# Moving the last first-layer normalisation's moment and root steps from VectorE to GpSimd, and reordering GpSimd's setup at the start of the second pass

A Trainium2 kernel in raw Bass, reviewed for correctness before it was run.

## The reference

~~~python
import numpy as np
import jax
import jax.numpy as jnp
def _softmax(x, axis=-1):
    return jax.nn.softmax(x, axis=axis)
def _gelu(x):
    return jax.nn.gelu(x, approximate=True)
def _silu(x):
    return jax.nn.silu(x)
def _sigmoid(x):
    return jax.nn.sigmoid(x)
def _layernorm(x, axis=-1, eps=1e-05):
    m = jnp.mean(x, axis=axis, keepdims=True)
    v = jnp.var(x, axis=axis, keepdims=True)
    return (x - m) / jnp.sqrt(v + eps)
def _scatter_add(tgt, idx, src, axis=0):
    return tgt.at[idx].add(src)
def _segment_sum(src, seg, n):
    return jax.ops.segment_sum(src, seg, n)
kernel_name = 'mk_adj_resnorm_d2_adj_r2_8fed75'
def setup_inputs(seed: int=0):
    np.random.seed(seed)
    _w = jnp.asarray
    def _rec_inputs():
        import jax
        import jax.numpy as jnp
        _gk = jax.random.key(seed)
        x = -0.0005207 + 1.001 * jax.random.normal(jax.random.fold_in(_gk, 1), (8192, 128), jnp.float32)
        _a = jax.random.bernoulli(jax.random.fold_in(_gk, 2), 0.000976562, (8192, 8192))
        _a = jnp.logical_or(_a, jnp.eye(8192, dtype=bool))
        _af = _a.astype(jnp.float32)
        _af = _af * jax.random.uniform(jax.random.fold_in(_gk, 3), (8192, 8192), jnp.float32, 0.05, 1)
        adj = _af
        return (x, adj)
    x, adj = _rec_inputs()
    def _L0_gnn_setup():
        import jax, jax.numpy as jnp
        import numpy as np
        IN_DIM = 128
        OUT_DIM = 128
        N = 8192
        key = jax.random.key(seed)
        k_x, k_adj, k_w, k_b = jax.random.split(key, 4)
        x = jax.random.normal(k_x, (N, IN_DIM), dtype=jnp.float32)
        adj = jax.random.uniform(k_adj, (N, N), dtype=jnp.float32)
        bound = 1.0 / np.sqrt(2 * IN_DIM)
        W = jax.random.uniform(k_w, (OUT_DIM, 2 * IN_DIM), dtype=jnp.float32, minval=-bound, maxval=bound)
        b = jax.random.uniform(k_b, (OUT_DIM,), dtype=jnp.float32, minval=-bound, maxval=bound)
        return {'x': x, 'adj': adj, 'W': W, 'b': b}
    _L0_gnn_all = _L0_gnn_setup()
    _L0_gnn_in = {k: v for k, v in _L0_gnn_all.items() if k in ('W', 'b')}
    del _L0_gnn_all
    def _L1_gnn_setup():
        import jax, jax.numpy as jnp
        import numpy as np
        ALPHA = 0.1
        N, F = (8192, 128)
        key = jax.random.key(seed)
        k1, k2, k3 = jax.random.split(key, 3)
        x = jax.random.normal(k1, (N, F), dtype=jnp.float32)
        adj = jax.random.uniform(k2, (N, N), dtype=jnp.float32)
        h = jax.random.normal(k3, (N, F), dtype=jnp.float32)
        return {'x': x, 'adj': adj, 'h': h}
    _L1_gnn_all = _L1_gnn_setup()
    _L1_gnn_in = {k: v for k, v in _L1_gnn_all.items() if k in ('h',)}
    del _L1_gnn_all
    return {'x': x, 'adj': adj, 'L0_gnn_W': _L0_gnn_in['W'], 'L0_gnn_b': _L0_gnn_in['b'], 'L1_gnn_h': _L1_gnn_in['h']}
def reference(x, adj, L0_gnn_W, L0_gnn_b, L1_gnn_h):
    import jax
    import jax.numpy as jnp
    def _L0_gnn_ref(x, adj, W, b):
        import jax, jax.numpy as jnp
        import numpy as np
        IN_DIM = 128
        OUT_DIM = 128
        N = 8192
        h_N = jnp.matmul(adj, x)
        h_cat = jnp.concatenate([x, h_N], axis=-1)
        out = jnp.maximum(jnp.einsum('nd,od->no', h_cat, W) + b, 0.0)
        return out
    def _L1_gnn_ref(x, adj, h):
        import jax, jax.numpy as jnp
        import numpy as np
        ALPHA = 0.1
        N, F = (8192, 128)
        return (1.0 - ALPHA) * (adj @ x) + ALPHA * h
    x = _layernorm(x + _L0_gnn_ref(x, adj, L0_gnn_W, L0_gnn_b), axis=-1)
    x = _layernorm(x + _L1_gnn_ref(x, adj, L1_gnn_h), axis=-1)
    return x
_drawn_inputs = setup_inputs
def setup_inputs(seed=0):
    import zlib
    import numpy as np
    out = dict(_drawn_inputs(seed))
    spreads = {}
    factors = {}
    for name, (base, spread) in spreads.items():
        noise = np.random.default_rng([zlib.crc32(name.encode()), seed]).standard_normal(out[name].shape)
        drawn = base * np.exp(spread * noise) if base else spread * noise
        out[name] = jnp.asarray(drawn.astype(out[name].dtype))
    for name, factor in factors.items():
        out[name] = (out[name] * factor).astype(out[name].dtype)
    return out
~~~

## The kernel before

This version passed the check below.

~~~python
from contextlib import ExitStack
import concourse.bass as bass
from concourse import mybir
F32 = mybir.dt.float32
F32R = mybir.dt.float32r
ALU = mybir.AluOpType
ACT = mybir.ActivationFunctionType
P = 128
NODES = 8192
FEAT = 128
GROUP = 512
GROUPS = NODES // GROUP
SUPERS = 8
PER_SUPER = GROUPS // SUPERS
LAG = GROUPS // 2
LAG_SUPER = SUPERS // 2
BLOCKS = GROUP // P
TILES = GROUPS
UNIT = 2 * GROUP
RAW_SLOTS = 4
SPLIT_SLOTS = 4
CHUNKS = 4
EPS = 1e-5
ALPHA = 0.1
CHAIN = 12
def second_pass_tiles(sup):
    return list(range((sup + LAG_SUPER if sup < LAG_SUPER else sup) * PER_SUPER, TILES))
class Body:
    def __init__(self, layer, sup, n, prev):
        self.layer, self.sup, self.n, self.prev = layer, sup, n, prev
        first = sup * PER_SUPER
        self.shared, self.extra = [], []
        if layer == 0:
            self.g = n
            own = list(range(first, TILES))
            self.shared = list(range(first))
            if sup < LAG_SUPER:
                self.base = n * (2 * TILES)
                self.stores = n
            else:
                self.extra = list(range(first - LAG, first))
                self.base = n * (2 * TILES + 2 * LAG) + (-LAG * 2 * LAG)
                self.stores = n * 2 + -LAG
        else:
            self.g = n - GROUPS
            own = second_pass_tiles(sup)
            before = PASS1_UNITS + sum(PER_SUPER * 2 * len(second_pass_tiles(s)) for s in range(sup))
            self.base = n * (2 * len(own)) + (before - (GROUPS + first) * 2 * len(own))
        self.tiles = ([("own", j) for j in own[:-2]] + [("shared", j) for j in self.shared[:-2]]
                      + [("extra", j) for j in self.extra] + [("shared", j) for j in self.shared[-2:]]
                      + [("own", j) for j in own[-2:]])
        self.units = 2 * len(self.tiles)
        self.after_extra = self.units - 8
        self.after_shared = self.units - 4
        self.late = layer == 1 and sup > 0
        if layer == 1:
            self.first2 = (self.base - PASS1_UNITS) // 2
    def slot(self, t):
        return t % RAW_SLOTS if self.layer == 0 else RING[(self.first2 + t) % len(RING)]
    def loaded(self, t):
        if self.layer == 0:
            return self.base * (16 // (2 * RAW_SLOTS)) + 16 * (t // RAW_SLOTS + 2)
        rounds = (self.first2 + t) // len(RING) + 1
        if self.slot(t) >= RAW_SLOTS:
            return 16 * rounds
        return 16 * (1 + PASS1_UNITS // (2 * RAW_SLOTS) + rounds)
PASS1_UNITS = GROUPS * 2 * TILES + (GROUPS - LAG) * 2 * LAG
PARTIAL_STORES = GROUPS + (GROUPS - LAG)
UNITS = PASS1_UNITS + sum(PER_SUPER * 2 * len(second_pass_tiles(s)) for s in range(SUPERS))
RING = [4, 5, 6, 7, 8, 9, 0, 1, 10, 2, 3]
DEPTH = 4
def turns(eng, run, last_apart=False):
    for n in range(PER_SUPER):
        run(Body(0, 0, n, 0 if n else None))
    for sup in range(1, SUPERS - 1 if last_apart else SUPERS):
        with eng.Fori(sup * PER_SUPER, (sup + 1) * PER_SUPER) as n:
            run(Body(0, sup, n, 0))
    if last_apart:
        for n in range(GROUPS - PER_SUPER, GROUPS):
            run(Body(0, SUPERS - 1, n, 0))
    for n in range(GROUPS, 2 * GROUPS):
        run(Body(1, (n - GROUPS) // PER_SUPER, n, 1 if n > GROUPS else 0))
def positive(value):
    return not isinstance(value, int) or value > 0
def resnorm_kernel(nc, xp, xt, at, w, bias, ht, out, partial):
    ctx = ExitStack()
    with ctx:
        def sb(name, shape, dt=F32):
            return ctx.enter_context(nc.sbuf_tensor(name, shape, dt))
        def sem(name):
            return ctx.enter_context(nc.semaphore(name))
        y1 = sb("y1", [P, NODES], F32R)
        y2 = sb("y2", [P, NODES], F32R)
        y1f, y2f = (t[:, :].bitcast(F32) for t in (y1, y2))
        raw = sb("raw", [P, RAW_SLOTS, 2 * UNIT])
        a1 = sb("a1", [P, SPLIT_SLOTS, UNIT], F32R)
        a2 = sb("a2", [P, SPLIT_SLOTS, UNIT], F32R)
        a1f = a1[:, :, :].bitcast(F32)
        wt = sb("wt", [P, 2, FEAT])
        biasb = sb("biasb", [P, FEAT])
        side = sb("side", [P, GROUP])
        ident = side[:, :P]
        hT = sb("hT", [P, GROUP])
        sumT = sb("sumT", [P, GROUP])
        part = sb("part", [P, GROUP])
        xs = sb("xs", [P, GROUP])
        res = sb("res", [P, GROUP])
        nrm = sb("nrm", [P, GROUP])
        stats = sb("stats", [P, BLOCKS, 6])
        small = sb("small", [P, 15, BLOCKS])
        (msum, mdif, m2, nmean, within, half, between, var, root, inv, square, term, factor, rstd, shift) = (
            small[:, k, :] for k in range(15))
        with nc.sbuf_tensor("xparts", [P, GROUPS, 2, GROUP], F32R) as xparts:
            pass
        spare = sb("spare", [P, GROUPS // 2, 2 * UNIT])
        parts_in = [spare[:, GROUPS // 2 - 1, k * GROUP:(k + 1) * GROUP] for k in range(DEPTH)]
        xf = xparts[:, :, :, :].bitcast(F32)
        xflat = xf.rearrange("p g h c -> p (g h c)")
        acc = ctx.enter_context(nc.psum_tensor("acc", [P, 2 * GROUP], F32))
        acc2 = ctx.enter_context(nc.psum_tensor("acc2", [P, GROUP], F32))
        acc1 = ctx.enter_context(nc.psum_tensor("acc1", [P, GROUP], F32))
        z = ctx.enter_context(nc.psum_tensor("z", [P, GROUP], F32))
        const_loaded = sem("const_loaded")
        ident_zero = sem("ident_zero")
        ident_ready = sem("ident_ready")
        slot_loaded = [sem(f"slot_loaded{k}") for k in range(len(RING))]
        x1_ready = sem("x1_ready")
        x2_ready = sem("x2_ready")
        a1_ready = sem("a1_ready")
        a2_ready = sem("a2_ready")
        units_used = sem("units_used")
        xt_loaded = sem("xt_loaded")
        h_loaded = sem("h_loaded")
        xs_ready = sem("xs_ready")
        sum0_ready = sem("sum0_ready")
        sum1_ready = sem("sum1_ready")
        z_ready = sem("z_ready")
        chain = sem("chain")
        biased = sem("biased")
        root_ready = sem("root_ready")
        norm_ready = sem("norm_ready")
        y1_ready = sem("y1_ready")
        y2_ready = sem("y2_ready")
        part_ready = sem("part_ready")
        part_stored = sem("part_stored")
        part_loaded = [sem(f"part_loaded{k}") for k in range(DEPTH)]
        mid_loaded = sem("mid_loaded")
        mid_added = sem("mid_added")
        mid_ready = sem("mid_ready")
        out_stored = [sem(f"out_stored{k}") for k in range(DEPTH)]
        last_stored = sem("last_stored")
        block = ctx.enter_context(nc.Block())
        def half_of(slot, half_):
            cols = slice(half_ * UNIT, (half_ + 1) * UNIT)
            return raw[:, slot, cols] if slot < RAW_SLOTS else spare[:, slot - RAW_SLOTS, cols]
        def norm_buffer(n):
            return (res, nrm, hT, part)[n % DEPTH]
        def moment_steps(eng, n):
            def step3():
                eng.wait_ge(chain, n * CHAIN + 2)
                eng.tensor_tensor(msum, stats[:, :, 1], stats[:, :, 4], ALU.add)
                eng.tensor_tensor(mdif, stats[:, :, 1], stats[:, :, 4], ALU.subtract)
                eng.tensor_tensor(m2, stats[:, :, 2], stats[:, :, 5], ALU.add).then_inc(chain, 1)
            def step4():
                eng.wait_ge(chain, n * CHAIN + 3)
                eng.tensor_scalar(nmean, msum, -0.5, None, ALU.mult)
                eng.tensor_scalar(within, m2, 1.0 / FEAT, EPS, ALU.mult, ALU.add)
                eng.tensor_scalar(half, mdif, 0.5, None, ALU.mult).then_inc(chain, 1)
            def step5():
                eng.wait_ge(chain, n * CHAIN + 4)
                eng.tensor_tensor(between, half, half, ALU.mult).then_inc(chain, 1)
            def step6():
                eng.wait_ge(chain, n * CHAIN + 5)
                eng.tensor_tensor(var, within, between, ALU.add).then_inc(chain, 1)
            return [step3, step4, step5, step6]
        def root_steps(eng, n):
            def step8():
                eng.wait_ge(chain, n * CHAIN + 7)
                eng.tensor_tensor(square, inv, inv, ALU.mult).then_inc(chain, 1)
            def step9():
                eng.wait_ge(chain, n * CHAIN + 8)
                eng.tensor_tensor(term, square, var, ALU.mult).then_inc(chain, 1)
            def step10():
                eng.wait_ge(chain, n * CHAIN + 9)
                eng.tensor_scalar(factor, term, -0.5, 1.5, ALU.mult, ALU.add).then_inc(chain, 1)
            def step11():
                eng.wait_ge(chain, n * CHAIN + 10)
                eng.tensor_tensor(rstd, factor, inv, ALU.mult).then_inc(chain, 1)
            def step12():
                eng.wait_ge(chain, n * CHAIN + 11)
                eng.tensor_tensor(shift, nmean, rstd, ALU.mult).then_inc(chain, 1)
            return [step8, step9, step10, step11, step12]
        def chunk(tile, c, part_):
            return tile[:, c * (GROUPS // CHUNKS):(c + 1) * (GROUPS // CHUNKS), part_, :]
        def blocks(tile):
            return tile[:, :].rearrange("p (b f) -> p b f", b=BLOCKS)
        @block.sync
        def _(sp):
            for c in range(CHUNKS):
                sp.dma_start(raw[:, c, :], xp[c]).then_inc(slot_loaded[c], 16)
            ahead = [(g - GROUPS, j) for g in range(GROUPS, 2 * GROUPS)
                     for _, j in Body(1, (g - GROUPS) // PER_SUPER, g, 1).tiles]
            def second_pass_load(i):
                slot = RING[i % len(RING)]
                if i >= len(RING):
                    sp.wait_ge(a2_ready, PASS1_UNITS + 2 * (i - len(RING)) + 2)
                elif slot < RAW_SLOTS:
                    sp.wait_ge(a2_ready, PASS1_UNITS - 2 * (RAW_SLOTS - slot) + 2)
                else:
                    done = last_turn.tiles.index(("shared", 2 * (slot - RAW_SLOTS) + 1))
                    sp.wait_ge(units_used, last_turn.base + 2 * done + 2)
                tile = at[ahead[i][0], ahead[i][1]]
                place = raw[:, slot, :] if slot < RAW_SLOTS else spare[:, slot - RAW_SLOTS, :]
                sp.dma_start(place, tile).then_inc(slot_loaded[slot], 16)
            last_turn = Body(0, SUPERS - 1, GROUPS - 1, 0)
            early = RING.index(0)
            def turn(b):
                if b.layer == 1:
                    for t in range(len(b.tiles)):
                        if b.first2 + t >= early:
                            second_pass_load(b.first2 + t)
                    return
                for t, (kind, j) in enumerate(b.tiles):
                    tile = at[b.n + -LAG, j] if kind == "extra" else at[b.g, j]
                    sp.lower_val(tile.offset * 4)
                    if isinstance(b.n, int) and b.n == 0 and t < RAW_SLOTS:
                        sp.wait_ge(x2_ready, t + 1)
                    else:
                        sp.wait_ge(a2_ready, b.base + (2 * t - 2 * RAW_SLOTS + 2))
                    sp.dma_start(raw[:, b.slot(t), :], tile).then_inc(slot_loaded[b.slot(t)], 16)
                    if isinstance(b.n, int) and b.n == GROUPS - 1 and t >= 7 and t % 2 == 1 and (t - 7) // 2 < early:
                        second_pass_load((t - 7) // 2)
            turns(sp, turn, last_apart=True)
            for n in (2 * GROUPS - 2, 2 * GROUPS - 1):
                sp.wait_ge(norm_ready, n + 1)
                sp.dma_start(out[n - GROUPS], blocks(norm_buffer(n))).then_inc(last_stored, 16)
            sp.wait_ge(last_stored, 2 * 16)
        @block.scalar
        def _(act):
            for c in range(CHUNKS):
                act.wait_ge(slot_loaded[c], 16)
                act.activation(chunk(xparts, c, 0), raw[:, c, :].rearrange("p (g c) -> p g c", g=GROUPS // CHUNKS),
                               ACT.Copy).then_inc(x1_ready, 1)
            def sum0_out(n):
                act.activation(sumT[:, :], acc[:, bass.ds(n % 2 * GROUP, GROUP)], ACT.Copy).then_inc(sum0_ready, 1)
            def root_step(n):
                act.wait_ge(chain, n * CHAIN + 6)
                act.activation(root, var, ACT.Sqrt).then_inc(root_ready, 1)
            def norm_step(n, layer, halves=(0, 1)):
                for half_ in halves:
                    if half_ == 0:
                        act.wait_ge(chain, n * CHAIN + CHAIN)
                        if layer == 0 and positive(n):
                            act.wait_ge(y2_ready, n)
                    before, after = (res, nrm) if layer == 0 else (norm_buffer(n), norm_buffer(n))
                    for k in range(half_ * BLOCKS // 2, (half_ + 1) * BLOCKS // 2):
                        last = act.activation(blocks(after)[:, k, :], blocks(before)[:, k, :], ACT.Identity,
                                              bias=shift[:, k:k + 1], scale=rstd[:, k:k + 1])
                if halves[-1] == 1:
                    last.then_inc(norm_ready, 1)
            def y1_step(n):
                act.wait_ge(norm_ready, n + 1)
                act.activation(y1[:, bass.ds(n * GROUP, GROUP)], nrm[:, :], ACT.Copy).then_inc(y1_ready, 1)
            def turn(b):
                prev = b.n + -1
                for u in range(b.units):
                    if u % 2 == 0:
                        act.wait_ge(slot_loaded[b.slot(u // 2)], b.loaded(u // 2))
                    if not (isinstance(b.n, int) and b.n == 0 and u < SPLIT_SLOTS):
                        act.wait_ge(units_used, b.base + (u - SPLIT_SLOTS + 1))
                    act.activation(a1[:, u % SPLIT_SLOTS, :], half_of(b.slot(u // 2), u % 2),
                                   ACT.Copy).then_inc(a1_ready, 1)
                    if u == 2 and b.prev == 0:
                        act.wait_ge(units_used, b.base)
                        if positive(prev):
                            act.wait_ge(z_ready, prev)
                        sum0_out(prev)
                    if b.shared and not b.extra and u == b.after_shared + 2:
                        act.wait_ge(units_used, b.base + b.after_shared)
                        act.wait_ge(part_stored, b.stores * 16)
                        act.activation(part[:, :], acc1[:, :], ACT.Copy).then_inc(part_ready, 1)
                    if b.prev == 0:
                        if u == (13 if b.layer == 0 else 8):
                            root_step(prev)
                        for half_ in range(2):
                            if u == (18 if b.layer == 0 else 10) + half_:
                                norm_step(prev, 0, halves=(half_,))
                        if u == (20 if b.layer == 0 else 11):
                            y1_step(prev)
                    if b.late:
                        if u == 1:
                            root_step(b.n + -2)
                        for half_ in range(2):
                            if u == min(3 + half_, b.units - 1):
                                norm_step(b.n + -2, 1, halves=(half_,))
            turns(act, turn)
            root_step(2 * GROUPS - 2)
            norm_step(2 * GROUPS - 2, 1)
            root_step(2 * GROUPS - 1)
        @block.vector
        def _(dve):
            for c in range(CHUNKS):
                dve.wait_ge(x1_ready, c + 1)
                dve.tensor_tensor(chunk(xparts, c, 1), raw[:, c, :].rearrange("p (g c) -> p g c", g=GROUPS // CHUNKS),
                                  chunk(xf, c, 0), ALU.subtract).then_inc(x2_ready, 1)
            def sum1_out(n):
                dve.wait_ge(part_loaded[n % DEPTH], (n - GROUPS) // DEPTH * 16 + 16)
                dve.tensor_tensor(sumT[:, :], acc[:, bass.ds(n % 2 * GROUP, GROUP)], parts_in[n % DEPTH],
                                  ALU.add).then_inc(sum1_ready, 1)
            def steps(n, layer, late=False, hurry=False):
                def done(ins):
                    ins.then_inc(chain, 1)
                def bias_step():
                    if positive(n):
                        dve.wait_ge(norm_ready, n)
                    dve.wait_ge(const_loaded, 32)
                    dve.wait_ge(z_ready, n + 1)
                    dve.tensor_tensor(blocks(res), blocks(z), biasb[:, :].unsqueeze(1).broadcast_to([P, BLOCKS, FEAT]),
                                      ALU.add).then_inc(biased, 1)
                def step1():
                    dve.wait_ge(xs_ready, n + 1)
                    if layer == 0:
                        dve.wait_ge(biased, n + 1)
                        done(dve.scalar_tensor_tensor(res[:, :], res[:, :], 0.0, xs[:, :], ALU.max, ALU.add))
                    else:
                        dve.wait_ge(chain, n * CHAIN)
                        if n - GROUPS < DEPTH:
                            dve.wait_ge(y2_ready, GROUPS)
                            dve.wait_ge(part_stored, PARTIAL_STORES * 16)
                        else:
                            dve.wait_ge(out_stored[n % DEPTH], (n - GROUPS) // DEPTH * 16)
                        dve.wait_ge(z_ready, n + 1)
                        done(dve.scalar_tensor_tensor(norm_buffer(n)[:, :], z[:, :], 1.0 - ALPHA, xs[:, :], ALU.mult, ALU.add))
                def step2():
                    dve.wait_ge(chain, n * CHAIN + 1)
                    source = res if layer == 0 else norm_buffer(n)
                    for k in range(BLOCKS):
                        last = dve.bn_stats(stats[:, k, :], blocks(source)[:, k, :])
                    done(last)
                def split_step():
                    dve.wait_ge(y1_ready, n + 1)
                    at_n = bass.ds(n * GROUP, GROUP)
                    dve.tensor_tensor(y2[:, at_n], nrm[:, :], y1f[:, at_n], ALU.subtract).then_inc(y2_ready, 1)
                def step7():
                    dve.wait_ge(root_ready, n + 1)
                    done(dve.reciprocal(inv, root))
                if hurry:
                    return ([(4, bias_step), (5, step1), (6, step2)] + list(zip((7, 7, 7, 7), moment_steps(dve, n)))
                            + [(9, step7)] + list(zip((9, 9, 9, 9, 9), root_steps(dve, n))) + [(12, split_step)])
                if layer == 0:
                    return ([(7, bias_step), (8, step1), (9, step2)] + list(zip((10, 11, 11, 12), moment_steps(dve, n)))
                            + [(14, step7)] + list(zip((15, 15, 16, 16, 17), root_steps(dve, n))) + [(21, split_step)])
                return [(1, step7)] if late else [(3, step1), (4, step2)]
            def turn(b):
                prev = b.n + -1
                todo = steps(prev, b.prev, hurry=b.layer == 1 and b.prev == 0) if b.prev is not None else []
                if b.late:
                    todo = steps(b.n + -2, 1, late=True) + todo
                for u in range(b.units):
                    dve.wait_ge(a1_ready, b.base + (u + 1))
                    dve.tensor_tensor(a2[:, u % SPLIT_SLOTS, :],
                                      half_of(b.slot(u // 2), u % 2),
                                      a1f[:, u % SPLIT_SLOTS, :], ALU.subtract).then_inc(a2_ready, 1)
                    for when, step in todo:
                        if min(when, b.units - 1) == u:
                            step()
                    if u == 1 and b.prev == 1:
                        dve.wait_ge(units_used, b.base)
                        dve.wait_ge(z_ready, prev)
                        sum1_out(prev)
                    if b.extra and u == b.after_extra + 1:
                        dve.wait_ge(units_used, b.base + b.after_extra)
                        dve.wait_ge(mid_loaded, (b.n - LAG) * 16 + 16)
                        dve.tensor_tensor(part[:, :], acc2[:, :], part[:, :], ALU.add).then_inc(mid_added, 1)
                    if b.extra and u == b.after_extra + 2:
                        dve.wait_ge(mid_added, b.n - (LAG - 1))
                        dve.wait_ge(h_loaded, b.n * 32 + (16 - LAG * 32))
                        dve.scalar_tensor_tensor(part[:, :], hT[:, :], ALPHA / (1.0 - ALPHA), part[:, :],
                                                 ALU.mult, ALU.add).then_inc(mid_ready, 1)
                    if b.extra and u == b.after_shared + 2:
                        dve.wait_ge(units_used, b.base + b.after_shared)
                        dve.wait_ge(h_loaded, b.n * 32 + (32 - LAG * 32))
                        dve.wait_ge(part_stored, b.stores * 16 + 16)
                        dve.scalar_tensor_tensor(part[:, :], hT[:, :], ALPHA / (1.0 - ALPHA), acc1[:, :],
                                                 ALU.mult, ALU.add).then_inc(part_ready, 1)
            turns(dve, turn)
            dve.wait_ge(units_used, UNITS)
            dve.wait_ge(z_ready, 2 * GROUPS - 1)
            sum1_out(2 * GROUPS - 1)
            n = 2 * GROUPS - 1
            for _, step in steps(n - 1, 1, late=True):
                step()
            for step in root_steps(dve, n - 1):
                step()
            for _, step in steps(n, 1):
                step()
            for step in moment_steps(dve, n):
                step()
            for _, step in steps(n, 1, late=True):
                step()
            for step in root_steps(dve, n):
                step()
            dve.wait_ge(chain, n * CHAIN + CHAIN)
            for k in range(BLOCKS):
                rows = blocks(norm_buffer(n))[:, k, :]
                last = dve.tensor_scalar(rows, rows, rstd[:, k:k + 1], shift[:, k:k + 1], ALU.mult, ALU.add)
            last.then_inc(norm_ready, 1)
        @block.tensor
        def _(pe):
            def x_parts(step):
                cols = slice(step % BLOCKS * FEAT, (step % BLOCKS + 1) * FEAT)
                return xparts[:, step // BLOCKS, 0, cols], xparts[:, step // BLOCKS, 1, cols]
            def y_parts(step):
                cols = slice(step * FEAT, (step + 1) * FEAT)
                return y1[:, cols], y2[:, cols]
            def three(dst, parts, slot, half_, first, last):
                w1, w2 = parts
                cols = slice(half_ * GROUP, (half_ + 1) * GROUP)
                pe.matmul(dst, w1, a1[:, slot, cols], start=first, stop=False)
                pe.matmul(dst, w2, a1[:, slot, cols], start=False, stop=False)
                return pe.matmul(dst, w1, a2[:, slot, cols], start=False, stop=last)
            def epilogue(n, layer):
                if layer == 0:
                    pe.wait_ge(const_loaded, 32)
                    pe.wait_ge(xt_loaded, n * 16 + 16)
                    pe.wait_ge(sum0_ready, n + 1)
                    for k in range(BLOCKS):
                        rows = slice(k * P, (k + 1) * P)
                        pe.matmul(z[:, rows], side[:, rows], wt[:, 0, :], start=True, stop=False)
                        last = pe.matmul(z[:, rows], sumT[:, rows], wt[:, 1, :], start=False, stop=True)
                else:
                    pe.wait_ge(ident_ready, 1)
                    pe.wait_ge(sum1_ready, n - (GROUPS - 1))
                    for k in range(BLOCKS):
                        rows = slice(k * P, (k + 1) * P)
                        last = pe.transpose(z[:, rows], sumT[:, rows], ident)
                last.then_inc(z_ready, 1)
            def turn(b):
                own = acc[:, bass.ds(b.n % 2 * GROUP, GROUP)]
                for t, (kind, j) in enumerate(b.tiles):
                    if isinstance(b.n, int) and b.n == 0 and j % (TILES // CHUNKS) == 0:
                        pe.wait_ge(x2_ready, j // (TILES // CHUNKS) + 1)
                    if kind == "shared" and j == b.shared[0]:
                        pe.wait_ge(y2_ready, b.shared[-1])
                        pe.wait_ge(part_ready, b.n - 1)
                    if kind == "shared" and j == b.shared[-1]:
                        pe.wait_ge(y2_ready, len(b.shared))
                    if b.layer == 1 and isinstance(b.n, int):
                        if t == 0:
                            pe.wait_ge(y2_ready, GROUPS - 1)
                        if j == GROUPS - 1:
                            pe.wait_ge(y2_ready, GROUPS)
                    for half_ in range(2):
                        u = 2 * t + half_
                        slot = u % SPLIT_SLOTS
                        pe.wait_ge(a2_ready, b.base + (u + 1))
                        for s in range(2):
                            step = j * BLOCKS + 2 * half_ + s
                            sub = (half_, s)
                            if kind == "extra":
                                last = three(acc2[:, :], y_parts(step), slot, s,
                                             (j, sub) == (b.extra[0], (0, 0)), (j, sub) == (b.extra[-1], (1, 1)))
                                continue
                            last = three(own, x_parts(step) if b.layer == 0 else y_parts(step), slot, s,
                                         (t, sub) == (0, (0, 0)), (t, sub) == (len(b.tiles) - 1, (1, 1)))
                            if kind == "shared":
                                last = three(acc1[:, :], y_parts(step), slot, s,
                                             (j, sub) == (b.shared[0], (0, 0)), (j, sub) == (b.shared[-1], (1, 1)))
                        last.then_inc(units_used, 1)
                    if b.prev == 1 - t:
                        epilogue(b.n + -1, b.prev)
            turns(pe, turn)
            pe.wait_ge(chain, (2 * GROUPS - 2) * CHAIN + 1)
            epilogue(2 * GROUPS - 1, 1)
        @block.gpsimd
        def _(pool):
            pool.dma_start(wt[:, :, :], w).then_inc(const_loaded, 16)
            pool.dma_start(biasb[:, :], bias).then_inc(const_loaded, 16)
            pool.memset(part[:, :], 0.0).then_inc(part_ready, 1)
            pool.wait_ge(part_ready, 1)
            for g in range(PER_SUPER):
                pool.dma_start(partial[g], part[:, :]).then_inc(part_stored, 16)
            pool.wait_ge(x2_ready, CHUNKS)
            def turn(b):
                first = isinstance(b.n, int) and b.n == 0
                at_g = bass.ds(b.g * GROUP, GROUP)
                if b.layer == 0:
                    if not first:
                        pool.wait_ge(z_ready, b.n)
                    pool.dma_start(side[:, :], xt[:, at_g]).then_inc(xt_loaded, 16)
                    if b.extra:
                        pool.dma_start(hT[:, :], ht[:, bass.ds(b.n * GROUP + -LAG * GROUP, GROUP)]).then_inc(h_loaded, 16)
                        pool.wait_ge(part_stored, b.stores * 16)
                        pool.dma_start(part[:, :], partial[b.n + -LAG]).then_inc(mid_loaded, 16)
                        pool.wait_ge(mid_ready, b.n - (LAG - 1))
                    if not first:
                        pool.wait_ge(chain, b.n * CHAIN + (1 - CHAIN))
                    pool.tensor_tensor(xs[:, :], xflat[:, bass.ds(b.g * (2 * GROUP), GROUP)],
                                       xflat[:, bass.ds(b.g * (2 * GROUP) + GROUP, GROUP)], ALU.add).then_inc(xs_ready, 1)
                    if b.extra:
                        pool.dma_start(partial[b.n + -LAG], part[:, :]).then_inc(part_stored, 16)
                        pool.dma_start(hT[:, :], ht[:, at_g]).then_inc(h_loaded, 16)
                    if b.shared:
                        pool.wait_ge(part_ready, b.n)
                        pool.dma_start(partial[b.g], part[:, :]).then_inc(part_stored, 16)
                else:
                    if b.late:
                        for step in root_steps(pool, b.n - 2):
                            step()
                    if isinstance(b.n, int) and b.n == GROUPS:
                        pool.wait_ge(z_ready, GROUPS)
                        pool.memset(ident, 0.0).then_inc(ident_zero, 1)
                        pool.wait_ge(ident_zero, 1)
                        pool.affine_select(out=ident, in_=ident, compare_op=ALU.not_equal, fill=1.0,
                                           base=0, pattern=[[-1, P]], channel_multiplier=1).then_inc(ident_ready, 1)
                        pool.wait_ge(part_stored, PARTIAL_STORES * 16)
                        pool.wait_ge(units_used, PASS1_UNITS)
                        for n in range(GROUPS, GROUPS + DEPTH - 1):
                            load_part(n)
                    else:
                        pool.wait_ge(sum1_ready, b.n - GROUPS)
                    if b.n + DEPTH - 1 < 2 * GROUPS:
                        load_part(b.n + DEPTH - 1)
                    if b.prev == 1:
                        for step in moment_steps(pool, b.n - 1):
                            step()
                    pool.wait_ge(chain, b.n * CHAIN + (1 - CHAIN))
                    if isinstance(b.n, int) and b.n == GROUPS:
                        pool.wait_ge(y2_ready, GROUPS)
                    pool.tensor_tensor(xs[:, :], y1f[:, at_g], y2f[:, at_g], ALU.add).then_inc(xs_ready, 1)
                    if b.late:
                        store(b.n - 2)
            def load_part(n):
                pool.dma_start(parts_in[n % DEPTH], partial[n - GROUPS]).then_inc(part_loaded[n % DEPTH], 16)
            def store(n):
                pool.wait_ge(norm_ready, n + 1)
                pool.dma_start(out[n - GROUPS], blocks(norm_buffer(n))).then_inc(out_stored[n % DEPTH], 16)
            turns(pool, turn)
            for n in range(2 * GROUPS - DEPTH, 2 * GROUPS):
                pool.wait_ge(out_stored[n % DEPTH], (GROUPS // DEPTH - (n >= 2 * GROUPS - 2)) * 16)
def kernel(x, adj, L0_gnn_W, L0_gnn_b, L1_gnn_h):
    import numpy as np
    import concourse.bacc as bacc
    from concourse.bass_utils import run_bass_kernel_spmd
    x, adj, w, b, h = (np.asarray(a) for a in (x, adj, L0_gnn_W, L0_gnn_b, L1_gnn_h))
    c = np.ascontiguousarray
    arrays = {
        "xp": c(x.reshape(CHUNKS, -1, P, FEAT).transpose(0, 2, 1, 3)).reshape(CHUNKS, P, -1),
        "xt": c(x.T),
        "ht": c(h.T),
        "at": c(adj.reshape(GROUPS, GROUP, TILES, BLOCKS, P).transpose(0, 2, 4, 3, 1)).reshape(
            GROUPS, TILES, P, BLOCKS * GROUP),
        "w": c(w.reshape(FEAT, 2, FEAT).transpose(2, 1, 0)),
        "bias": c(np.broadcast_to(b, (P, FEAT))),
    }
    nc = bacc.Bacc("TRN2", target_bir_lowering=False, num_devices=1)
    ins = {k: nc.dram_tensor(k, a.shape, mybir.dt.from_np(a.dtype), kind="ExternalInput").ap()
           for k, a in arrays.items()}
    out = nc.dram_tensor("out", (NODES, FEAT), F32, kind="ExternalOutput").ap()
    partial = nc.dram_tensor("partial", (GROUPS, P, GROUP), F32).ap()
    resnorm_kernel(nc, ins["xp"], ins["xt"], ins["at"], ins["w"], ins["bias"], ins["ht"],
                   out.rearrange("(g b p) f -> g p b f", g=GROUPS, b=BLOCKS), partial)
    r = run_bass_kernel_spmd(nc, [arrays], core_ids=[0])
    return r.results[0]["out"]
~~~

## The change

At the start of the second pass, VectorE both splits adjacency tiles and runs the whole layer-norm chain for group 15, on which the last tile of that turn depends. The change leaves bias, residual, `bn_stats`, the reciprocal and the y split on VectorE, and gives the small moment and Newton-root arithmetic to GpSimd, as groups 16 to 29 already do. GpSimd's turn 16 is reordered so that the partial-sum loads are issued first, then the identity is built, then the chain steps run. A wait on `xs_ready` covers the region that the loads overwrite.

~~~diff
--- before.py
+++ after.py
@@ -344,10 +344,9 @@
                 def step7():
                     dve.wait_ge(root_ready, n + 1)
                     done(dve.reciprocal(inv, root))
                 if hurry:
-                    return ([(4, bias_step), (5, step1), (6, step2)] + list(zip((7, 7, 7, 7), moment_steps(dve, n)))
-                            + [(9, step7)] + list(zip((9, 9, 9, 9, 9), root_steps(dve, n))) + [(12, split_step)])
+                    return [(4, bias_step), (5, step1), (6, step2), (9, step7), (12, split_step)]
                 if layer == 0:
                     return ([(7, bias_step), (8, step1), (9, step2)] + list(zip((10, 11, 11, 12), moment_steps(dve, n)))
                             + [(14, step7)] + list(zip((15, 15, 16, 16, 17), root_steps(dve, n))) + [(21, split_step)])
                 return [(1, step7)] if late else [(3, step1), (4, step2)]
@@ -507,23 +506,27 @@
                     if b.late:
                         for step in root_steps(pool, b.n - 2):
                             step()
                     if isinstance(b.n, int) and b.n == GROUPS:
-                        pool.wait_ge(z_ready, GROUPS)
-                        pool.memset(ident, 0.0).then_inc(ident_zero, 1)
-                        pool.wait_ge(ident_zero, 1)
-                        pool.affine_select(out=ident, in_=ident, compare_op=ALU.not_equal, fill=1.0,
-                                           base=0, pattern=[[-1, P]], channel_multiplier=1).then_inc(ident_ready, 1)
                         pool.wait_ge(part_stored, PARTIAL_STORES * 16)
                         pool.wait_ge(units_used, PASS1_UNITS)
+                        pool.wait_ge(xs_ready, GROUPS)
                         for n in range(GROUPS, GROUPS + DEPTH - 1):
                             load_part(n)
                     else:
                         pool.wait_ge(sum1_ready, b.n - GROUPS)
                     if b.n + DEPTH - 1 < 2 * GROUPS:
                         load_part(b.n + DEPTH - 1)
-                    if b.prev == 1:
-                        for step in moment_steps(pool, b.n - 1):
+                    if b.n == GROUPS:
+                        pool.wait_ge(z_ready, GROUPS)
+                        pool.memset(ident, 0.0).then_inc(ident_zero, 1)
+                        pool.wait_ge(ident_zero, 1)
+                        pool.affine_select(out=ident, in_=ident, compare_op=ALU.not_equal, fill=1.0,
+                                           base=0, pattern=[[-1, P]], channel_multiplier=1).then_inc(ident_ready, 1)
+                    for step in moment_steps(pool, b.n - 1):
+                        step()
+                    if b.n == GROUPS:
+                        for step in root_steps(pool, b.n - 1):
                             step()
                     pool.wait_ge(chain, b.n * CHAIN + (1 - CHAIN))
                     if isinstance(b.n, int) and b.n == GROUPS:
                         pool.wait_ge(y2_ready, GROUPS)
~~~

## The check

The check is the build for the chip, then a run in the instruction-level simulator with its race detector on. The run must end, and the outputs must be finite and agree with the reference within bounds. The ways it can end:

A. it passes
B. a data race: two accesses to the same memory (SBUF, PSUM or DRAM) that nothing orders, a PSUM bank conflict among them
C. a semaphore race: a wait that different increments can meet, or an increment or clear that is not ordered with a wait and can change what the wait sees
D. deadlock or hang: instructions wait on each other for ever, whether the build finds the cycle, the simulator stops, or the run times out
E. NaN or inf turns up in an output or on the way
F. wrong values: finite, but they differ from the reference by more than the check allows
G. a read of memory that was never written or still holds another tile's data, or an access out of bounds
H. the build refuses the kernel: no space, an operand or instruction that the hardware rules do not allow, or a check of the builder such as low-precision accumulation
I. the chip stops the program with an error

## The review, before the run

**Chain counts, group 15 (CHAIN = 12, base 180).** DVE step1 raises `chain` to 181 and step2 raises it to 182. GpSimd step3 waits 182, and steps 3–6 reach 186.

ACT `root_step(15)` waits 186 and raises `root_ready` to 16. DVE step7 waits 16 and raises `chain` to 187. GpSimd steps 8–12 wait 187 to 191 and reach 192. `norm_step(15)` waits 192, and DVE step1 of group 16 also waits `n * CHAIN` = 192.

Each of the twelve increments happens once. Each change of engine passes through a wait, so no wait can be met by a stray increment. Groups 16 to 29 already used this DVE/GpSimd alternation. `if b.prev == 1` was dropped, which adds only b.n = 16; later turns are unchanged.

**Deadlock, turn 16 (8 tiles, 16 units).**
- GpSimd first waits `part_stored` 24·16. The stores are 2 initial, 14 shared and 8 extra, which make 24, all issued by turn 15.
- `units_used >= PASS1_UNITS` is met at the end of PE's first pass. `xs_ready >= 16` is met by GpSimd's own add in turn 15.
- `z_ready >= 16` comes from PE after t = 1. That needs `sum0_out(15)` at ACT u = 2, which needs nothing from GpSimd's turn 16.
- Steps 3–6 need DVE u = 6. ACT then blocks at u = 8 for 186, which GpSimd supplies without ACT.
- DVE step7 at u = 9 needs ACT's u = 9 copy, which follows `root_step`. That copy needs `units_used` base + 6, so only PE units 0–5.
- ACT blocks at u = 10 for 192, and DVE has already passed u = 9.
- PE needs `y2_ready` 16 only at j = 15, which is t = 7 (u = 14). `split_step` runs at DVE u = 12, after `y1_step` at ACT u = 11. There is no cycle.

**Small buffers.**
- `msum`, `mdif`, `m2`, `nmean`, `within`, `half`, `between`, `square`, `term` and `factor` were last touched by DVE for group 14. GpSimd's wait for 182 follows all of that.
- `var`: ACT's read for group 14 precedes DVE step7(14) through `root_ready`, and so precedes 182.
- `rstd` and `shift`: ACT `norm_step(14)` reads them. DVE `bias_step(15)` waits `norm_ready >= 15` before step1, and the `root_ready` path orders it again.
- `stats` and `inv` are rewritten by DVE for group 16 only after it waits for 192, so GpSimd's reads are finished.
- Group 16's GpSimd writes of `rstd` and `shift` come after ACT `root_step(16)`, which follows `norm_step(15)` on ACT.

**Least trusted place: the earlier `load_part`.** `parts_in` is spare slot 7, which lies over `xparts` groups 14 and 15. GpSimd's own `xs` add for group 15 reads group 15 there, and the DMA is asynchronous.

Formerly the `ident_zero` wait drained that add before the loads. With the identity moved below, that cover is gone, but `pool.wait_ge(xs_ready, GROUPS)` replaces it exactly, as the 16th increment is that add's own completion. PE's last reads of tiles 14 and 15 are covered by `units_used`. The DRAM `partial` rows are covered by `part_stored`. Nothing in the load needed the `z_ready` wait. Adjacency loads use spare slots 0–6 only.

**Identity.** `ident` is `side[:, :P]`. The memset still follows `z_ready >= 16`, after PE has read `side` for group 15. `ident_zero` still orders the select. PE needs `ident_ready` only in turn 17.

**`xs`.** The overwrite for group 16 waits `chain >= 181` and `y2_ready >= 16`, as before.

**Build and numerics.** The second pass is unrolled, so `b.n == GROUPS` compares integers. The same operations on the same SBUF slices already run on GpSimd for later groups, and none touches PSUM, which the Trainium skill's PSUM page says GpSimd cannot reach. `reciprocal` stays on DVE and `Sqrt` on ACT. The formulas are unchanged, and every value is written before it is read.

A 0.94, B 0.025, C 0.008, D 0.012, E 0.002, F 0.005, G 0.003, H 0.004, I 0.001

Forecast: A.

## The result

The version passed the check.

## An earlier try

An earlier version of this change failed with a data race:

~~~text
RaceCondition: Single-core race (core 0)
WRITE(spare) without proper synchronization with prior op READ(xparts) which is Pool instruction #85, but this WRITE is only synchronized with Pool instructions through #78. The current op is SDMA packets on SWDGE queue 0 (qPoolDynamic) engines 0,1,2,3,4,5,6,7,8,9,10,11,12,13,14,15 (#68 on engine 0).
Prior Instruction I-12031 :  PL TensorTensor out=[dt.float32@xs_set:[[512, 128], [1, 512]]] in=[dt.float32@xparts_set:R[Pool_tmp_12036][[16384, 128], [1, 512]], dt.float32@xparts_set:R[Pool_tmp_12042][[16384, 128], [1, 512]]] op=AluOpType.add  update:S[xs_ready]++1
Current Instruction I-12058 :  PL DMACopy out=[dt.float32@spare_set+15360:[[16384, 128], [1, 512]]] in=[dt.float32@partial_set+131072:[[512, 128], [1, 512]]] queue=qPoolDynamic mode=Copy oob_is_err=True cce_op=AluOpType.bypass single_packet=False ant_dge_precooked=False  update:S[part_loaded2]+=16
~~~

From that version to this one:

~~~diff
--- before.py
+++ after.py
@@ -509,6 +509,7 @@
                     if isinstance(b.n, int) and b.n == GROUPS:
                         pool.wait_ge(part_stored, PARTIAL_STORES * 16)
                         pool.wait_ge(units_used, PASS1_UNITS)
+                        pool.wait_ge(xs_ready, GROUPS)
                         for n in range(GROUPS, GROUPS + DEPTH - 1):
                             load_part(n)
                     else:
~~~

## Which parts matter

Each of these was run through the same check:

- the change without its part at lines 348 to 349 (from `return ([(4, bias_step), (5, step1), (6, step2)] + list(zip((7, 7, 7, `) of the kernel before: failed with a data race ("RaceCondition: Single-core race (core 0) / WRITE(small) without proper synchronization with prior op WRITE(small) which is DVE instruction #998, but this WRITE is only synchronized with DVE instructions through #996. / Prior Instruction I-5832 : DVE TensorTensor wait:S[chain]>=182 out=[dt.float32@small_set:[[60, 128], [1, 4]]] in=[dt.float32@stats_set+1:[[24, 128], [6, 4]], dt.float32@stats_set+4:[[24, 128], [6, 4]]] op=AluOpType.add ")
- the change without its part at lines 511 to 518 (from `pool.wait_ge(z_ready, GROUPS)`) of the kernel before: failed with a data race ("RaceCondition: Single-core race (core 0) / WRITE(side) without proper synchronization with prior op WRITE(side) which is Pool instruction #91, but this WRITE is only synchronized with Pool instructions through #89. / Prior Instruction I-12057 :  PL TensorScalarAffineSelect out=[dt.float32@side_set:[[512, 128], [1, 128]]] in=[R[Pool_val_1065353216_12058], dt.float32@side_set:[[512, 128], [1, 128]]] base=0 pattern=[[-1, 128]] channel_multiplier=1 compare_op=AluOpType.not_equal fill_value=nan  update:S[ident_ready]++1")
- the change without its part at lines 524 to 525 (from `if b.prev == 1:`) of the kernel before: deadlocked ("DeadlockException: Deadlock detected! / simulate(): machine quiescent with 54 timeline(s) still parked — deadlock: /   core 0 I-10500: parked on DeviceAcquire { device: Engine { engine: PE, component: WAIT_STAGE }, role: OTHER, parts: DeviceParts { mask: 65535, mode: 0 } }")

## Why

The riskiest place is the loads into `parts_in`. `spare` row slot 7 starts at element 14336. `parts_in[2]` and `parts_in[3]` therefore start at 15360 and 15872, which is where `xparts` group 15 lies (15·1024). GpSimd's last `xs` add of the first pass reads exactly that.

Before the change, `pool.wait_ge(ident_zero, 1)` stood between the add and the loads. It waits on a later GpSimd instruction, so it also covered the add. Moving the identity below the loads removed that cover.

The earlier try decides this point. It differs only in lacking `pool.wait_ge(xs_ready, GROUPS)`, and it failed with `WRITE(spare) without proper synchronization with prior op READ(xparts)`. The write is at `spare_set+15360`, reads `partial_set+131072` (row 2) and raises `part_loaded2`, so it is the load for group 18.

The loads for 16 and 17 lie over group 14. GpSimd's add for group 14 was already ordered through `chain`: in turn 15 GpSimd waits 15·12 − 11 = 169, which is step1 of group 14, and that step had waited for `xs_ready`.

The new wait is exact. Only GpSimd's add raises `xs_ready`, once per turn, so 16 is the completion of the group 15 add. A threshold of `GROUPS - 1` would stop at group 14's add; that is not run.

The second place is the chain for group 15, with base 180. DVE raises it to 182, GpSimd to 186, DVE's reciprocal to 187 and GpSimd to 192. ACT reads `var` after 186 and normalises after 192.

Both halves of the move must be made together:
- With DVE's steps left in, both engines would run them. The run without lines 348 to 349 failed on `WRITE(small)`. The prior instruction waits `S[chain]>=182` and reads `stats_set+1` and `stats_set+4`, which is DVE's `msum` add for group 15.
- With `if b.prev == 1:` kept, GpSimd would skip group 15, because `b.prev` is 0 in turn 16. The run without lines 524 to 525 deadlocked. That run also lacked the new identity block and the `root_steps` call, which belong to the same part. By reading, ACT waits in turn 16 at u = 8 in `root_step(15)` for 186. The steps that would raise it belong in GpSimd's turn 16, and there they are missing. `chain` stays at 182, ACT makes no further copies, and DVE and then PE stop behind it. The message printed shows only a parked PE timeline.

The third place is `ident`, which lies in `side`. The memset follows `pool.wait_ge(z_ready, GROUPS)`, so PE has finished with `side`. The run without lines 511 to 518 kept the old identity block as well as the new one, and raced on `WRITE(side)`: nothing on GpSimd waits for `ident_ready` before the second memset. That run also lacked the `xs_ready` wait, but the old `ident_zero` wait stood before the loads, and its first reported fault was on `side`, not `spare`. This fits the account of the first place.

There is no cycle in turn 16. DVE's reciprocal at u = 9 needs ACT's copy for u = 9, its tenth in the turn, which of PE's units in the turn needs only 0 to 5. PE needs `y2_ready` 16 only at its eighth tile, and `split_step` comes at DVE u = 12.

The evidence does not settle whether the identity had to move at all, nor whether the change saves time. The left-out parts are large, so no run tests the new `moment_steps` and `root_steps` calls singly.

## On a chip

The pass says nothing of speed: the Trainium skill's SBUF page says that a DVE instruction with two SBUF inputs contends with a GpSimd instruction that reads SBUF. The small steps now on GpSimd in turn 16 may therefore wait behind DVE's tile subtractions, whose two inputs are both in SBUF. Nothing shown measures the change on a chip.

## The review in hindsight

The forecast was right, and the deciding step was naming the earlier `load_part` as the place that deserved least trust. The review saw that slot 7 of `spare` lies over `xparts` groups 14 and 15, that the old `ident_zero` wait had covered the `xs` add, and that "`pool.wait_ge(xs_ready, GROUPS)` replaces it exactly". The earlier try, which lacked just that line, raced on those two accesses.

The chain count of 182, 186, 187 and 192, with one engine per stretch, agrees with the runs that left out one half of the move.

One thing was left undone there: the review did not say which of the four loads touch group 15, nor what orders the add for group 14 against the other two. Both follow from offsets and from the `chain` wait in turn 15, and the conclusion stands.

## What to carry to other kernels

When a block with a semaphore wait is moved, list everything that the wait ordered by its position, and not only its own data: here a wait for a memset also kept a DMA from overtaking an earlier read on the same engine. An engine that issues a DMA over bytes it has itself just read with a compute instruction needs a wait that covers that read's completion, or an explicit drain. When steps of a counted chain move from one engine to another, remove and add them together: keeping both gave a race, and having neither gave a deadlock.
